# A change to a kernel

A Trainium2 kernel in raw Bass. Each change is traced through the code before it is run; then its result is given, and at the end why.

## The inputs

From the reference program:

~~~python
kernel_name = 'mk_decoder_postln_d1_seqx_r4_5c2a32'
~~~

The reference program's inputs, by name, type and shape:

~~~text
x: float32 [16, 112, 256]
ctx_2048: float32 [16, 375, 512]
mask_BxS2_if0: int32 [16, 375]
L0_attn_W_in: float32 [1024, 256]
L0_attn_conv_w: float32 [512, 4]
L0_attn_conv_b: float32 [512]
L0_attn_log_dt: float32 [512]
L0_attn_log_A_real: float32 [512, 8]
L0_attn_A_imag: float32 [512, 8]
L0_attn_C_re: float32 [512, 8]
L0_attn_C_im: float32 [512, 8]
L0_attn_D: float32 [512]
L0_attn_W_out: float32 [256, 512]
L0_xattn_W_in: float32 [256, 256]
L0_xattn_b_in: float32 [256]
L0_xattn_g_res: float32 [256]
L0_xattn_g_init: float32 [512]
L0_ffn_Wr: float32 [8, 256]
L0_ffn_br: float32 [8]
L0_ffn_W1: float32 [8, 1024, 256]
L0_ffn_b1: float32 [8, 1024]
L0_ffn_W2: float32 [8, 256, 1024]
L0_ffn_b2: float32 [8, 256]
~~~

## The kernel

This version passes the check below. Parts that the changes do not touch are left out, as marked.

~~~python
from contextlib import ExitStack
import math
import numpy as np
import concourse.bass as bass
from concourse import mybir
F32 = mybir.dt.float32
BF16 = mybir.dt.bfloat16
I32 = mybir.dt.int32
ALU = mybir.AluOpType
ACT = mybir.ActivationFunctionType
AX_X = mybir.AxisListType.X
NB, L, D = 16, 112, 256
H, MODES, TAPS = 512, 8, 4
C, PATCHES = 512, 375
NE, FF = 8, 1024
T = NB * L
P = 128
HT = H // P
DT = D // P
FT = FF // P
NC = 4
CB = NB // NC
CW = CB * L
NFFT = 2 * L
PT, PP = 3, 125
LO, LA = 16, L // 16
TILES = (T - NE) // P + NE
TPE = -(-T // P)
EPS = 1e-5
LOGP = -0.001
DECAY = -math.log(-math.expm1(LOGP))
BCOEF = math.exp(LOGP)
MAGIC = 1.5 * 2.0 ** 23
TWO_PI_HI = 6.28125
TWO_PI_LO = 2 * math.pi - TWO_PI_HI
PI_BELOW = 3.1415925
PAST = 1.0e4
def constant_columns():
    t = np.arange(L)
    parts = {}
    def put(name, a):
        full = np.zeros((P, a.shape[1]), np.float32)
        full[:a.shape[0]] = a
        parts[name] = full
    put("ident", np.eye(P))
    put("iota", np.tile(np.arange(P), (P, 1)))
    put("part", np.arange(P)[:, None])
    lags = list(LO * np.arange(LA)) + list(range(LO)) + [0.5]
    put("lags", np.tile(np.array(lags), (P, 1)))
    put("m_half", np.full((P, 1), -0.5))
    put("eps", np.full((P, 1), EPS))
    angle = 2 * np.pi * np.outer(t, t) / NFFT
    cos, sin = np.cos(angle), np.sin(angle)
    nyquist = (-1.0) ** t
# ... lines 55 to 70 left out
    put("seq_first_mT", np.tile(np.arange(NB) * L - T, (P, 1)))
    put("expert_m8", np.tile(np.arange(NE) - NE, (P, NB)))
    not_first = np.ones((NE, NB))
    not_first[:, 0] = 0
    put("seq_reset", np.tile(not_first.ravel(), (P, 1)))
    put("tile_from", np.tile(P * np.arange(TPE), (P, NE)))
    put("tile_no", np.tile(np.arange(TILES).repeat(NE), (P, 1)))
# ... lines 78 to 81 left out
    return at, np.concatenate(list(parts.values()), axis=1)
def need(engine, semaphore, value):
    if not (isinstance(value, int) and value <= 0):
        engine.wait_ge(semaphore, value)
def decoder_layer(nc, ins, out):
    at, _ = constant_columns()
    n_const = max(b for _, b in at.values())
    NLAG = LA + LO + 1
    with ExitStack() as ctx:
        def sb(name, shape, dt=F32):
            return ctx.enter_context(nc.sbuf_tensor(name, shape, dt))
        def sem(name):
            return ctx.enter_context(nc.semaphore(name))
        x2_rows = nc.dram_tensor("x2_rows", (T + 1, D), F32, kind="Internal").ap()
        ps = ctx.enter_context(nc.psum_tensor("ps", [P, 8, 512], F32))
        class Region:
            def __init__(self, tensor, words):
                self.tensor, self.words, self.used = tensor, words, 0
            def cut(self, words, rows=P):
                self.used += words
                assert self.used <= self.words, (self.used, self.words)
                return self.tensor[0:rows, self.used - words:self.used]
        consts = sb("consts", [P, n_const])
        n_early = at["eps"][1]
        def const(name, rows=P):
            a, b = at[name]
            return consts[0:rows, a:b]
# ... lines 109 to 112 left out
        w_x = sb("w_x", [P, DT, D])
        g_res = sb("g_res", [P, DT])
        w_r = sb("w_r", [P, DT, NE])
        b_r = sb("b_r", [L, NE])
        g_init = sb("g_init", [L, D])
# ... lines 118 to 168 left out
        plug = shared[0:L, 0:T]
        decay = shared[0:L + 1, 0:T]
        b2 = shared[:, :].rearrange("p (e d) -> p e d", e=NE)
        N_B = 10176
        stage_b = sb("stage_b", [P, N_B])
        r = Region(stage_b, N_B)
        def two(words, rows=P):
            return r.cut(2 * words, rows).rearrange("p (r n) -> p r n", r=2)
        prod = r.cut(4 * H, L).rearrange("p (s h) -> p s h", s=4)
        y_spec = r.cut(2 * H, L).rearrange("p (s h) -> p s h", s=2)
        z_act, gated = two(HT * L), two(HT * L)
        x_res, x1, x2_sum, x2, ctx_sb = two(D, L), two(D, L), two(D, L), two(D, L), two(C, L)
        late = r.used
        x1_pre = r.cut(D, L)
        x1_t, x2_t = two(DT * L), two(DT * L)
        u = two(D, L + 1)
        decay_b = two(L, L + 1)
        ctx_sq = r.cut(C // 2, L).bitcast(BF16)
        small_b = r.cut(80, L)
        bn = [small_b[:, 0:6], small_b[:, 6:12]]
        mv = [[small_b[:, 12 + 4 * n + 2 * q:14 + 4 * n + 2 * q] for q in range(2)] for n in range(2)]
        nr = [[small_b[:, 20 + 8 * n + 4 * q:24 + 8 * n + 4 * q] for q in range(2)] for n in range(2)]
        cs = [small_b[:, 36 + 4 * q:40 + 4 * q] for q in range(2)]
        rr = [small_b[:, 44 + 4 * q:48 + 4 * q] for q in range(2)]
        r = Region(stage_b, N_B)
        run = stage_b[0:L, late:late + T]
        r = Region(stage_b, N_B)
# ... lines 196 to 217 left out
        f_bn, f_mv, f_nr = r.cut(6), two(2), two(2)
# ... lines 219 to 225 left out
        b_step, ends_ps, ends_sb, hits_set, count_ps = (
            sem(s) for s in ("b_step", "ends_ps", "ends_sb", "hits_set", "count_ps"))
        run_set, plug_set, plug_scan, plug_ready, fall_step, decay_set, decay_kept = (
            sem(s) for s in ("run_set", "plug_set", "plug_scan", "plug_ready", "fall_step", "decay_set",
                             "decay_kept"))
# ... lines 231 to 236 left out
            sem(s) for s in ("dft_ps", "prod_set", "y_set", "z_ps", "z_set", "idft_ps", "gate_set", "out_ps"))
        x_loaded = [sem(f"x_loaded{q}") for q in range(2)]
        c_loaded = [sem(f"c_loaded{q}") for q in range(2)]
        pre_set, bn1_set, mv1_set, nr1_step, r1_set, x1_set = (
            sem(s) for s in ("pre_set", "bn1_set", "mv1_set", "nr1_step", "r1_set", "x1_set"))
        sq_set, cs_step, cs_set, u_set = (sem(s) for s in ("sq_set", "cs_step", "cs_set", "u_set"))
        x1t_ps, x1t_set, cross_ps, sum1_set, sum2_set = (
            sem(s) for s in ("x1t_ps", "x1t_set", "cross_ps", "sum1_set", "sum2_set"))
        bn2_set, mv2_set, nr2_step, r2_set, x2_set = (
            sem(s) for s in ("bn2_set", "mv2_set", "nr2_step", "r2_set", "x2_set"))
        x2_stored = [sem(f"x2_stored{q}") for q in range(2)]
        x2t_ps, x2t_set, logit_ps, logit_set = (
            sem(s) for s in ("x2t_ps", "x2t_set", "logit_ps", "logit_set"))
# ... lines 250 to 257 left out
        fb_set, fs_set, fbn_set, fmv_set, fn_step, fr_set, y_done = (
            sem(s) for s in ("fb_set", "fs_set", "fbn_set", "fmv_set", "fn_step", "fr_set", "y_done"))
        index_set, g_index_set = sem("index_set"), sem("g_index_set")
        PRO, EPI = 6, 4
        F_PRO, F_UNROLL = 4, 4
        F_AHEAD = 3
        def b_steps(engine, step):
            for s in range(PRO):
                step(s // 2, s % 2)
            with engine.Fori(PRO // 2, NB // 2) as pair:
                for q in range(2):
                    step(pair, q)
            for s in range(NB, NB + EPI):
                step(s // 2, s % 2)
        def seq(pair, q, lag):
            par, half = (q - lag) % 2, pair + (q - lag) // 2
            b = 2 * half + par
            if isinstance(b, int) and not 0 <= b < NB:
                return None, par, half
            return b, par, half
        def f_steps(engine, step, finish=None):
            groups = (TPE + 2 - F_PRO) // F_UNROLL
            for s in range(F_PRO):
# ... lines 281 to 286 left out
                def end(tiles):
                    for n in range(s, tiles + 2):
                        step(n // F_UNROLL, n % F_UNROLL, tiles)
                    if finish:
                        finish(tiles)
# ... lines 292 to 300 left out
        def tile_of(group, q, lag, tiles):
            place, g = (q - lag) % F_UNROLL, group + (q - lag) // F_UNROLL
            i = F_UNROLL * g + place
            if isinstance(i, int) and not 0 <= i < tiles:
                return None, place, g
            return i, place, g
        def apart(engine, *waits):
            waits = [(s, v if isinstance(v, int) else engine.snap(v)) for s, v in waits]
            if not all(isinstance(v, int) for _, v in waits):
                engine.wait_ge(loaded["consts"], 16)
            for s, v in waits:
                need(engine, s, v)
        K_PHASE = 7
        block = ctx.enter_context(nc.Block())
        @block.sync
        def _(sp):
# ... lines 317 to 319 left out
            def load_hid(c):
                sp.dma_start(hid_t[:, :, c * CW:(c + 1) * CW], ins["x_t"][:, :, c * CW:(c + 1) * CW])\
                  .then_inc(hid_loaded[c], 16)
# ... lines 323 to 340 left out
            def step(pair, q):
                b, par, half = seq(pair, q, 4)
                if b is not None:
                    sp.wait_ge(x2_set, b + 1)
                    sp.dma_start(x2_rows[bass.ds(b * L, L), :], x2[:, par, :]).then_inc(x2_stored[par], 16)
                b, par, half = seq(pair, q, 1)
                if b is not None:
                    sp.wait_ge(dft_ps, b + 1)
                    sp.dma_start(w2_flat[:, bass.ds(b * H, H)], w2_pieces[:, bass.ds(b * H, H)])\
                      .then_inc(loaded["w2"], 16)
                b, par, half = seq(pair, q, 0)
                if b is None:
                    return
                need(sp, u_set, b - 1)
                sp.dma_start(ctx_sb[:, par, :], ins["ctx"][b, :, :]).then_inc(c_loaded[par], 16)
                need(sp, pre_set, b - 1)
                sp.dma_start(x_res[:, par, :], ins["x"][b, :, :]).then_inc(x_loaded[par], 16)
                if isinstance(b, int) and b == 0:
                    sp.wait_ge(spec_set, HT)
                    sp.wait_ge(xt_ps, HT * NC)
                    sp.wait_ge(loaded["pad"], 16)
                if not isinstance(b, int):
                    sp.wait_ge(decay_set, 1)
                sp.dma_start(w1[:, half, par, :], ins["w1"][:, half, par, :]).then_inc(loaded["w1"], 16)
            b_steps(sp, step)
            sp.wait_ge(out_ps, NB)
            sp.wait_ge(gate_set, NB)
            sp.wait_ge(cross_ps, NB)
            sp.dma_start(shared[:, :], ins["b2"].to_broadcast([P, NE * D])).then_inc(loaded["b2"], 16)
            for e in range(NE // 2, NE):
                if e == NE - 1:
# ... lines 372 to 374 left out
        def _(pool):
            g = nc.gpsimd
            g.memset(ones16[:, :], 1.0).then_inc(ones_set, 1)
            g.memset(pad_row, 0.0).then_inc(pad_set, 1)
            pool.wait_ge(loaded["consts_early"], 16)
            g.tensor_copy(pick, ident[0:LA, 0:LA].unsqueeze(2).to_broadcast([LA, LA, L])).then_inc(pick_set, 1)
            done = 0
            def link(ins_):
                nonlocal done
                done += 1
                ins_.then_inc(k_pool, 1)
                pool.wait_ge(k_pool, done)
            def mul(o, a, b):
                link(g.tensor_tensor(o, a, b, ALU.mult))
            def add(o, a, b):
                link(g.tensor_tensor(o, a, b, ALU.add))
            def sub(o, a, b):
                link(g.tensor_tensor(o, a, b, ALU.subtract))
            def scale(o, a, m, c=0.0):
                link(g.tensor_scalar(o, a, m, c, ALU.mult, ALU.add))
            a_re, a_im, c_re, c_im = (ssm[:, n, :] for n in range(4))
            K = [km[:, n, :] for n in range(24)]
# ... lines 397 to 468 left out
                        modes_c[:, h], modes_a[:, h, a].unsqueeze(1).to_broadcast([P, LO, 2 * MODES]), ALU.mult)
                last.then_inc(k_prod_set, 1)
            m_half = const("m_half", L)
            def rsqrt(o, a, tmp_, chain, count):
                g.tensor_tensor(tmp_, a, const("eps", a.shape[0]), ALU.add).then_inc(chain, 1)
                pool.wait_ge(chain, count + 1)
                return g.tensor_tensor(o, tmp_, m_half[0:o.shape[0]], ALU.pow)
            pool.wait_ge(loaded["consts"], 16)
            g.tensor_copy(tri16[:, :], const("earlier", L)).then_inc(tri_set, 1)
            g.tensor_copy(iota16[:, :], const("iota", L)).then_inc(tri_set, 1)
            def step(pair, q):
                b, par, half = seq(pair, q, 1)
                if b is not None:
                    pool.wait_ge(sq_set, b + 1)
                    need(pool, u_set, b - 1)
                    g.tensor_tensor(cs[par][:, 1:2], cs[par][:, 0:1], const("eps", L), ALU.add).then_inc(cs_step, 1)
                    pool.wait_ge(cs_step, b + 1)
                    g.tensor_tensor(rr[par][:, 0:1], cs[par][:, 1:2], m_half, ALU.pow).then_inc(cs_set, 1)
                b, par, half = seq(pair, q, 0)
                if b is not None:
                    pool.wait_ge(prod_set, b + 1)
                    need(pool, idft_ps, b)
                    g.tensor_tensor(y_spec[:, 0, :], prod[:, 0, :], prod[:, 1, :], ALU.subtract)
                    g.tensor_tensor(y_spec[:, 1, :], prod[:, 2, :], prod[:, 3, :], ALU.add).then_inc(y_set, 1)
                b, par, half = seq(pair, q, 2)
                if b is not None:
                    pool.wait_ge(mv1_set, b + 1)
                    need(pool, x1_set, b - 1)
                    need(pool, sum1_set, b - 1)
                    n_ = nr[0][par]
                    rsqrt(n_[:, 1:2], mv[0][par][:, 1:2], n_[:, 0:1], nr1_step, 5 * b).then_inc(nr1_step, 1)
                    pool.wait_ge(nr1_step, 5 * b + 2)
                    g.tensor_tensor(n_[:, 2:3], mv[0][par][:, 1:2], n_[:, 1:2], ALU.mult).then_inc(nr1_step, 1)
                    pool.wait_ge(nr1_step, 5 * b + 3)
                    g.tensor_tensor(n_[:, 2:3], n_[:, 2:3], n_[:, 1:2], ALU.mult).then_inc(nr1_step, 1)
                    pool.wait_ge(nr1_step, 5 * b + 4)
                    rsqrt(n_[:, 3:4], n_[:, 2:3], n_[:, 0:1], nr1_step, 5 * b + 4).then_inc(r1_set, 1)
                b, par, half = seq(pair, q, 3)
                if b is not None:
                    pool.wait_ge(mv2_set, b + 1)
                    need(pool, x2_set, b - 1)
                    rsqrt(nr[1][par][:, 1:2], mv[1][par][:, 1:2], nr[1][par][:, 0:1], nr2_step, b)\
                        .then_inc(r2_set, 1)
            b_steps(pool, step)
            pool.wait_ge(in_tile_set, 1)
            g.tensor_tensor(token_parts[:, :, 0, :], in_tile,
# ... lines 515 to 518 left out
            def take_index(i, place):
                g.tensor_copy(g_index[:, place, :], token_of[:, bass.ds(i, 1)]).then_inc(g_index_set, 1)
            def gather(place, index):
                g.indirect_dma_start(rows[:, place, :], None, x2_rows, bass.IndirectOffsetOnAxis(
                    ap=index, axis=0)).then_inc(rows_loaded[place], 16)
# ... lines 524 to 527 left out
            def f_step(group, q, tiles=TILES):
# ... lines 529 to 537 left out
                if ahead is not None:
                    pool.wait_ge(g_index_set, ahead - F_AHEAD + 1)
                if i is not None:
                    g.tensor_tensor(f_nr[:, par, 0:1], f_mv[:, par, 1:2], const("eps"), ALU.add).then_inc(fn_step, 1)
                if ahead is not None:
                    gather(a_place, g_index[:, a_place, :])
                if i is not None:
                    pool.wait_ge(fn_step, i + 1)
                    g.tensor_tensor(f_nr[:, par, 1:2], f_nr[:, par, 0:1], m_half_f, ALU.pow).then_inc(fr_set, 1)
                    apart(pool, (y_done, i + 1))
                    g.tensor_copy(f_index[:, par, :], token_of[:, bass.ds(i, 1)]).then_inc(index_set, 1)
                    apart(pool, (index_set, i + 1))
                    g.indirect_dma_start(out, bass.IndirectOffsetOnAxis(
                        ap=f_index[:, par, :], axis=0), y_row[:, par, :], None,
                        bounds_check=last_token, oob_is_err=False).then_inc(rows_out[place], 16)
            def finish(tiles):
                for i in range(tiles + 1, min(tiles + F_AHEAD, TILES)):
                    pool.wait_ge(rows_loaded[i % 4], 16 * (i // 4 + 1))
                for place in range(4):
                    pool.wait_ge(rows_out[place], 16 * len(range(place, tiles, 4)))
            f_steps(pool, f_step, finish)
        @block.scalar
        def _(act):
# ... lines 561 to 570 left out
            def a_step(c, h):
                unit = HT * c + h
                par = h % 2
                act.wait_ge(in_ps, unit + 1)
                need(act, act_x, unit - 1)
                a.activation(conv_acc[:, par, :], ps[:, h, 0:CW], ACT.Copy, scale=conv_w[:, h, TAPS - 1:TAPS])\
                 .then_inc(acc_set, 1)
            def a_silu(unit, h):
                par = h % 2
                act.wait_ge(conv_done, unit + 1)
                need(act, xt_ps, unit - 1)
                a.activation(conv_x[:, par, :], conv_acc[:, par, :], ACT.Silu, bias=conv_b[:, h:h + 1])\
                 .then_inc(act_x, 1)
            def a_move(c, h):
                unit = HT * c + h
                act.wait_ge(xt_ps, unit + 1)
                a.activation(x_time[:, bass.ds(CB * c, CB), h * P:(h + 1) * P],
                             ps[0:L, 4 + h % 2, :].rearrange("p (b h) -> p b h", b=CB), ACT.Copy)\
                 .then_inc(xt_set, 1)
            def a_unit(c, h):
                before = (c, h - 1) if h else (c - 1, HT - 1)
                if not (isinstance(c, int) and before[0] < 0):
                    a_silu(HT * c + h - 1, (h - 1) % HT)
                if not (isinstance(c, int) and (c, h) == (NC - 1, HT - 1)):
                    a_step(*((c, h + 1) if h < HT - 1 else (c + 1, 0)))
                before2 = (c, h - 2) if h >= 2 else (c - 1, h + HT - 2)
                if not (isinstance(c, int) and before2[0] < 0):
                    a_move(*before2)
# ... lines 599 to 620 left out
            for h in range(HT):
                tile = slice(h * P, (h + 1) * P)
                act.wait_ge(kern_ps, h + 1)
                a.activation(kern_t[:, tile], ps[0:L, 4, tile], ACT.Copy).then_inc(kern_sb, 1)
                act.wait_ge(spec_ps, h + 1)
                a.activation(spec[:, :, tile], ps[0:L, 5:8, tile], ACT.Copy).then_inc(spec_set, 1)
            def step(pair, q):
                b, par, half = seq(pair, q, 1)
                if b is not None:
                    act.wait_ge(c_loaded[par], 16 * (half + 1))
                    need(act, cs_set, b - 1)
                    need(act, sq_set, b)
                    a.activation(ctx_sq, ctx_sb[:, par, :], ACT.Square, scale=C ** -0.5, accum_out=cs[par][:, 0:1])\
                     .then_inc(sq_set, 1)
                b, par, half = seq(pair, q, 2)
                if b is not None:
                    act.wait_ge(decay_set, 1)
                    need(act, cross_ps, b - 1)
                    a.activation(decay_b[:, par, :], decay[:, bass.ds(b * L, L)], ACT.Copy).then_inc(decay_kept, 1)
                b, par, half = seq(pair, q, 0)
                if b is not None:
                    act.wait_ge(z_ps, b + 1)
                    need(act, gate_set, b - 1)
                    a.activation(z_act[:, par, :], ps[:, 2, 0:HT * L], ACT.Silu).then_inc(z_set, 1)
                b, par, half = seq(pair, q, 3)
                if b is not None:
                    act.wait_ge(x1t_ps, b + 1)
                    need(act, cross_ps, b - 1)
                    a.activation(x1_t[:, par, :], ps[:, 5, 0:DT * L], ACT.Copy).then_inc(x1t_set, 1)
                b, par, half = seq(pair, q, 4)
                if b is not None:
                    act.wait_ge(x2t_ps, b + 1)
                    need(act, logit_ps, b - 1)
                    a.activation(x2_t[:, par, :], ps[:, 7, 0:DT * L], ACT.Copy).then_inc(x2t_set, 1)
                if isinstance(pair, int) and (pair, q) == (0, 0):
                    act.wait_ge(plug_ready, 2)
                    a.activation(fall, fall, ACT.Exp, scale=-DECAY).then_inc(fall_step, 1)
# ... lines 658 to 673 left out
            def move_rows(i, place):
                par = place % 2
                act.wait_ge(rt_ps, i + 1)
                need(act, ht_ps, i - 1)
                a.activation(rows_t[:, par, :], ps[:, 6, 0:D], ACT.Copy).then_inc(rt_set, 1)
# ... lines 679 to 684 left out
        def _(dve):
# ... lines 686 to 703 left out
            def phase(ins_):
                nonlocal done
                done += 1
                ins_.then_inc(k_phase, 1)
                dve.wait_ge(k_phase, done)
# ... lines 709 to 771 left out
            dve.wait_ge(plug_ready, 1)
            v.tensor_scalar(fall, plug, const("part", L), 0.0, ALU.subtract, ALU.max).then_inc(plug_ready, 1)
            dve.wait_ge(loaded["consts"], 16)
            def normalize(o, src, m, rs):
                return v.tensor_scalar(o, src, m, rs, ALU.subtract, ALU.mult)
            def step(pair, q):
                b, par, half = seq(pair, q, 3)
                if b is not None:
                    dve.wait_ge(r1_set, b + 1)
                    need(dve, x1t_ps, b - 1)
                    need(dve, sum1_set, b - 1)
                    normalize(x1[:, par, :], x1_pre, mv[0][par][:, 0:1], nr[0][par][:, 1:2]).then_inc(x1_set, 1)
                b, par, half = seq(pair, q, 0)
                if b is not None:
                    dve.wait_ge(dft_ps, b + 1)
                    dve.wait_ge(spec_set, HT)
                    need(dve, y_set, b)
                    for n, (x_part, k_part) in enumerate(((0, 0), (1, 1), (0, 1), (1, 2))):
                        last = v.tensor_tensor(prod[:, n, :], ps[0:L, x_part, :], spec[:, k_part, :], ALU.mult)
                    last.then_inc(prod_set, 1)
                b, par, half = seq(pair, q, 4)
                if b is not None:
                    dve.wait_ge(r2_set, b + 1)
                    need(dve, x2t_ps, b - 1)
                    need(dve, x2_stored[par], 16 * half)
                    normalize(x2[:, par, :], x2_sum[:, par, :], mv[1][par][:, 0:1], nr[1][par][:, 1:2])\
                        .then_inc(x2_set, 1)
                b, par, half = seq(pair, q, 2)
                if b is not None:
                    dve.wait_ge(cs_set, b + 1)
                    dve.wait_ge(b_step, 6 + DT + 1)
                    need(dve, cross_ps, b - 1)
                    v.scalar_tensor_tensor(u[0:L, par, :], ctx_sb[:, par, 0:D], rr[par][:, 0:1], g_init[:, :],
                                           ALU.mult, ALU.mult).then_inc(u_set, 1)
                b, par, half = seq(pair, q, 1)
                if b is not None:
                    dve.wait_ge(idft_ps, b + 1)
# ... lines 809 to 813 left out
                if b is not None:
                    dve.wait_ge(out_ps, b + 1)
                    dve.wait_ge(x_loaded[par], 16 * (half + 1))
                    need(dve, x1_set, b)
                    v.tensor_tensor(x1_pre, ps[0:L, 4, 0:D], x_res[:, par, :], ALU.add).then_inc(pre_set, 1)
                    dve.wait_ge(pre_set, b + 1)
                    v.bn_stats(bn[0], x1_pre).then_inc(bn1_set, 1)
                    apart(dve, (bn1_set, b + 1), (r1_set, b - 1))
                    v.bn_aggr(mv[0][par], bn[0]).then_inc(mv1_set, 1)
                b, par, half = seq(pair, q, 3)
                if b is not None:
                    dve.wait_ge(cross_ps, b + 1)
                    dve.wait_ge(x1_set, b + 1)
                    need(dve, x2_set, b - 1)
                    s2 = x2_sum[:, par, :]
                    v.scalar_tensor_tensor(s2, ps[0:L, 6, 0:D], nr[0][par][:, 3:4], x1[:, par, :],
                                           ALU.mult, ALU.add).then_inc(sum1_set, 1)
                    dve.wait_ge(sum1_set, b + 1)
                    v.tensor_tensor(s2, s2, ps[0:L, 6, D:2 * D], ALU.add).then_inc(sum2_set, 1)
                    dve.wait_ge(sum2_set, b + 1)
                    v.bn_stats(bn[1], s2).then_inc(bn2_set, 1)
                    apart(dve, (bn2_set, b + 1), (r2_set, b - 1))
                    v.bn_aggr(mv[1][par], bn[1]).then_inc(mv2_set, 1)
                b, par, half = seq(pair, q, 4)
                if b is not None:
# ... lines 839 to 841 left out
                if isinstance(pair, int) and (pair, q) == (0, 0):
                    dve.wait_ge(loaded["small"], 16 * 9)
                    for k in range(DT):
                        v.tensor_scalar(w_x[:, k, :], w_x[:, k, :], g_res[:, k:k + 1], None, ALU.mult).then_inc(b_step, 1)
                    v.tensor_scalar(g_init[:, :], g_init[:, :], BCOEF, None, ALU.mult).then_inc(b_step, 1)
                if isinstance(pair, int) and (pair, q) == (0, 1):
                    dve.wait_ge(fall_step, 1)
# ... lines 849 to 852 left out
            def link(ins_):
                nonlocal done
                done += 1
                ins_.then_inc(r_step, 1)
                dve.wait_ge(r_step, done)
# ... lines 858 to 916 left out
            def take_w1(i, place):
                e = dve.value_load(tile_expert[0:1, bass.ds(i, 1)], min_val=0, max_val=NE - 1)
                need(dve, ht_ps, i - 1)
                v.tensor_copy(w1_now[place % 2], w1[:, e, :, :]).then_inc(w1_now_set, 1)
# ... lines 921 to 950 left out
        def _(pe):
# ... lines 952 to 958 left out
            def a_in(c, h):
                unit = HT * c + h
                need(pe, conv_done, unit - HT + 1)
                for k in range(DT):
                    last_ = m.matmul(ps[:, h, 0:CW], w_in[:, k, h * P:(h + 1) * P],
                                     hid_t[:, k, bass.ds(c * CW, CW)], start=(k == 0), stop=(k == DT - 1))
                last_.then_inc(in_ps, 1)
            def a_turn(unit, h):
                pe.wait_ge(act_x, unit + 1)
                need(pe, xt_set, unit - 1)
                for b in range(CB):
                    last_ = m.transpose(ps[0:L, 4 + h % 2, b * P:(b + 1) * P],
                                        conv_x[:, h % 2, b * L:(b + 1) * L], ident)
                last_.then_inc(xt_ps, 1)
            def a_unit(c, h):
                a_in(c, h)
                a_turn(HT * c + h - 2, (h - 2) % HT)
# ... lines 976 to 1002 left out
            def transform(pair, q):
                b, par, half = seq(pair, q, 0)
                if b is not None:
                    need(pe, prod_set, b)
                    m.matmul(ps[0:L, 0, :], const("f_re", L), x_time[:, b, :], start=True, stop=True)
                    m.matmul(ps[0:L, 1, :], const("f_im", L), x_time[:, b, :], start=True, stop=True)\
                     .then_inc(dft_ps, 1)
            def gate_input(pair, q):
                b, par, half = seq(pair, q, 0)
                if b is not None:
                    need(pe, z_set, b)
                    for h in range(HT):
                        for k in range(DT):
                            last_ = m.matmul(ps[:, 2, h * L:(h + 1) * L], w_in[:, k, H + h * P:H + (h + 1) * P],
                                             hid_t[:, k, bass.ds(b * L, L)], start=(k == 0), stop=(k == DT - 1))
                    last_.then_inc(z_ps, 1)
            def turn_kernel(h):
                pe.wait_ge(k_sum, 2 * (h + 1))
                m.transpose(ps[0:L, 4, h * P:(h + 1) * P], kern[:, h, :], ident).then_inc(kern_ps, 1)
            def kernel_spectrum(h):
                tile = slice(h * P, (h + 1) * P)
                pe.wait_ge(kern_sb, h + 1)
                need(pe, spec_set, h)
                for s, name in enumerate(("f_re", "f_im0", "f_d")):
                    last = m.matmul(ps[0:L, 5 + s, tile], const(name, L), kern_t[:, tile], start=True, stop=True)
                last.then_inc(spec_ps, 1)
# ... lines 1029 to 1042 left out
            def step(pair, q):
                if not (isinstance(pair, int) and (pair, q) == (0, 0)):
                    for part in ((gate_input, transform) if isinstance(pair, int) and (pair, q) == (0, 1)
                                 else (transform, gate_input)):
                        part(pair, q)
                b, par, half = seq(pair, q, 1)
                if b is not None:
                    pe.wait_ge(y_set, b + 1)
                    need(pe, gate_set, b)
                    for h in range(HT):
                        for s, name in enumerate(("g_re", "g_im")):
                            last_ = m.matmul(ps[:, 3, h * L:(h + 1) * L], y_spec[:, s, h * P:(h + 1) * P],
                                             const(name, L), start=(s == 0), stop=(s == 1))
                    last_.then_inc(idft_ps, 1)
                b, par, half = seq(pair, q, 3)
                if b is not None:
                    pe.wait_ge(x1_set, b + 1)
                    need(pe, x1t_set, b)
                    for k in range(DT):
                        last_ = m.transpose(ps[:, 5, k * L:(k + 1) * L], x1[:, par, k * P:(k + 1) * P],
                                            ident[0:L, 0:L])
                    last_.then_inc(x1t_ps, 1)
                b, par, half = seq(pair, q, 2)
                if b is not None:
                    pe.wait_ge(gate_set, b + 1)
                    need(pe, pre_set, b)
                    for h in range(HT):
                        last_ = m.matmul(ps[0:L, 4, 0:D], gated[:, par, h * L:(h + 1) * L], w_out[:, h, :],
                                         start=(h == 0), stop=(h == HT - 1))
                    last_.then_inc(out_ps, 1)
                b, par, half = seq(pair, q, 4)
                if b is not None:
                    pe.wait_ge(x2_set, b + 1)
                    need(pe, x2t_set, b)
                    need(pe, logit_set, b)
                    for k in range(DT):
                        last_ = m.transpose(ps[:, 7, k * L:(k + 1) * L], x2[:, par, k * P:(k + 1) * P],
                                            ident[0:L, 0:L])
                    last_.then_inc(x2t_ps, 1)
                b, par, half = seq(pair, q, 3)
                if b is not None:
                    pe.wait_ge(x1t_set, b + 1)
                    pe.wait_ge(b_step, 6 + DT + 1)
                    need(pe, sum2_set, b)
                    for k in range(DT):
                        m.matmul(ps[0:L, 6, 0:D], x1_t[:, par, k * L:(k + 1) * L], w_x[:, k, :],
                                 start=(k == 0), stop=(k == DT - 1))
                    pe.wait_ge(u_set, b + 1)
                    pe.wait_ge(decay_kept, b + 1)
                    m.matmul(ps[0:L, 6, D:2 * D], decay_b[:, par, :], u[:, par, :], start=True, stop=True)\
                     .then_inc(cross_ps, 1)
                b, par, half = seq(pair, q, 4)
                if b is not None:
                    pe.wait_ge(x2t_set, b + 1)
                    for k in range(DT):
                        last_ = m.matmul(ps[0:L, 7, 256:256 + NE], x2_t[:, par, k * L:(k + 1) * L], w_r[:, k, :],
                                         start=(k == 0), stop=(k == DT - 1))
                    last_.then_inc(logit_ps, 1)
            b_steps(pe, step)
            pe.wait_ge(ones_set, 1)
# ... lines 1103 to 1113 left out
            def turn_rows(i, place, gr):
                pe.wait_ge(rows_loaded[place], 16 * (gr + 1))
                need(pe, rt_set, i)
                for k in range(DT):
                    last_ = m.transpose(ps[:, 6, k * P:(k + 1) * P], rows[:, place, k * P:(k + 1) * P], ident)
                last_.then_inc(rt_ps, 1)
# ... lines 1120 to 1150 left out
def kernel(**inputs):
# ... lines 1152 to 1156 left out
    def rows(x, tiles):
        return x.reshape(tiles, P, *x.shape[1:]).swapaxes(0, 1)
# ... lines 1159 to 1187 left out
    for name, x in laid.items():
        x = _np.ascontiguousarray(x)
        arrays[f"in_{name}"] = x
        ins[name] = nc.dram_tensor(f"in_{name}", x.shape, _mybir.dt.from_np(x.dtype), kind="ExternalInput").ap()
    out = nc.dram_tensor("out_0", (T, D), F32, kind="ExternalOutput").ap()
# ... lines 1193 to 1196 left out
~~~

## The check

Each version is built for the chip and then run in the instruction-level simulator with its race detector on. The run must end, and the outputs must be finite and agree with the reference within bounds. A version can fail by a data race, a semaphore race, a deadlock, NaN or inf, wrong values, a read of memory that it has not written, or a refusal by the build. The simulator fills memory that was never written with NaN and refuses most reads of bytes that still belong to an earlier tile. The race detector takes semaphore waits and drains, with what follows from them, as order. Queue order serves between TensorE's matmuls and transposes, except in the row-tile case below; on another engine it does not order a compute instruction's write after an earlier compute instruction's read, whatever the distance. It also counts as data races, when nothing orders them, two engines on one PSUM bank and 32-partition quadrant, reads included; two matmuls from different row tiles of one tiling mode into one bank and quadrant; and two Pool instructions in which different Q7 cores both read or both write the same 16 partitions, the cores being counted from each operand's start partition. A wait on an engine's compute instruction covers its earlier compute instructions. Most reads of SBUF or PSUM bytes last written under another tensor's name are refused, padding included.

## Change 1, to the kernel above

~~~diff
--- before.py
+++ after.py
@@ -27,6 +27,7 @@
 TILES = (T - NE) // P + NE
 TPE = -(-T // P)
 EPS = 1e-5
+EPS_R = EPS * EPS / (1 + EPS)
 LOGP = -0.001
 DECAY = -math.log(-math.expm1(LOGP))
 BCOEF = math.exp(LOGP)
@@ -48,7 +49,7 @@
     lags = list(LO * np.arange(LA)) + list(range(LO)) + [0.5]
     put("lags", np.tile(np.array(lags), (P, 1)))
     put("m_half", np.full((P, 1), -0.5))
-    put("eps", np.full((P, 1), EPS))
+    put("eps", np.tile(np.array([EPS, EPS_R]), (P, 1)))
     angle = 2 * np.pi * np.outer(t, t) / NFFT
     cos, sin = np.cos(angle), np.sin(angle)
     nyquist = (-1.0) ** t
@@ -169,7 +170,7 @@
         plug = shared[0:L, 0:T]
         decay = shared[0:L + 1, 0:T]
         b2 = shared[:, :].rearrange("p (e d) -> p e d", e=NE)
-        N_B = 10176
+        N_B = 10960
         stage_b = sb("stage_b", [P, N_B])
         r = Region(stage_b, N_B)
         def two(words, rows=P):
@@ -179,17 +180,19 @@
         z_act, gated = two(HT * L), two(HT * L)
         x_res, x1, x2_sum, x2, ctx_sb = two(D, L), two(D, L), two(D, L), two(D, L), two(C, L)
         late = r.used
-        x1_pre = r.cut(D, L)
+        x1_pre, x1_r = two(D, L), two(D, L)
         x1_t, x2_t = two(DT * L), two(DT * L)
         u = two(D, L + 1)
         decay_b = two(L, L + 1)
         ctx_sq = r.cut(C // 2, L).bitcast(BF16)
-        small_b = r.cut(80, L)
-        bn = [small_b[:, 0:6], small_b[:, 6:12]]
-        mv = [[small_b[:, 12 + 4 * n + 2 * q:14 + 4 * n + 2 * q] for q in range(2)] for n in range(2)]
-        nr = [[small_b[:, 20 + 8 * n + 4 * q:24 + 8 * n + 4 * q] for q in range(2)] for n in range(2)]
-        cs = [small_b[:, 36 + 4 * q:40 + 4 * q] for q in range(2)]
-        rr = [small_b[:, 44 + 4 * q:48 + 4 * q] for q in range(2)]
+        small_b = r.cut(80, L + 1)
+        bn = [small_b[0:L, 0:6], small_b[0:L, 6:12]]
+        mv = [[small_b[0:L, 12 + 4 * n + 2 * q:14 + 4 * n + 2 * q] for q in range(2)] for n in range(2)]
+        nr = [[small_b[0:L, 20 + 8 * n + 4 * q:24 + 8 * n + 4 * q] for q in range(2)] for n in range(2)]
+        cs = small_b[0:L, 36:38]
+        cs_eps = small_b[0:L, 38:40]
+        rr = small_b[:, 44:46]
+        ve = [small_b[0:L, 46 + 4 * q:49 + 4 * q] for q in range(2)]
         r = Region(stage_b, N_B)
         run = stage_b[0:L, late:late + T]
         r = Region(stage_b, N_B)
@@ -237,11 +240,12 @@
             sem(s) for s in ("dft_ps", "prod_set", "y_set", "z_ps", "z_set", "idft_ps", "gate_set", "out_ps"))
         x_loaded = [sem(f"x_loaded{q}") for q in range(2)]
         c_loaded = [sem(f"c_loaded{q}") for q in range(2)]
-        pre_set, bn1_set, mv1_set, nr1_step, r1_set, x1_set = (
-            sem(s) for s in ("pre_set", "bn1_set", "mv1_set", "nr1_step", "r1_set", "x1_set"))
-        sq_set, cs_step, cs_set, u_set = (sem(s) for s in ("sq_set", "cs_step", "cs_set", "u_set"))
-        x1t_ps, x1t_set, cross_ps, sum1_set, sum2_set = (
-            sem(s) for s in ("x1t_ps", "x1t_set", "cross_ps", "sum1_set", "sum2_set"))
+        pre_set, bn1_set, mv1_set, nr1_step, r1_set, x1r_set, x1_set = (
+            sem(s) for s in ("pre_set", "bn1_set", "mv1_set", "nr1_step", "r1_set", "x1r_set", "x1_set"))
+        sq_set, cs_step, cs_set, u_set, one_set = (
+            sem(s) for s in ("sq_set", "cs_step", "cs_set", "u_set", "one_set"))
+        x1t_ps, x1t_set, cross_ps, sum2_set = (
+            sem(s) for s in ("x1t_ps", "x1t_set", "cross_ps", "sum2_set"))
         bn2_set, mv2_set, nr2_step, r2_set, x2_set = (
             sem(s) for s in ("bn2_set", "mv2_set", "nr2_step", "r2_set", "x2_set"))
         x2_stored = [sem(f"x2_stored{q}") for q in range(2)]
@@ -262,12 +266,7 @@
         F_PRO, F_UNROLL = 4, 4
         F_AHEAD = 3
         def b_steps(engine, step):
-            for s in range(PRO):
-                step(s // 2, s % 2)
-            with engine.Fori(PRO // 2, NB // 2) as pair:
-                for q in range(2):
-                    step(pair, q)
-            for s in range(NB, NB + EPI):
+            for s in range(NB + EPI):
                 step(s // 2, s % 2)
         def seq(pair, q, lag):
             par, half = (q - lag) % 2, pair + (q - lag) // 2
@@ -352,6 +351,7 @@
                 if b is None:
                     return
                 need(sp, u_set, b - 1)
+                need(sp, sq_set, b - 1)
                 sp.dma_start(ctx_sb[:, par, :], ins["ctx"][b, :, :]).then_inc(c_loaded[par], 16)
                 need(sp, pre_set, b - 1)
                 sp.dma_start(x_res[:, par, :], ins["x"][b, :, :]).then_inc(x_loaded[par], 16)
@@ -359,7 +359,7 @@
                     sp.wait_ge(spec_set, HT)
                     sp.wait_ge(xt_ps, HT * NC)
                     sp.wait_ge(loaded["pad"], 16)
-                if not isinstance(b, int):
+                if b >= PRO:
                     sp.wait_ge(decay_set, 1)
                 sp.dma_start(w1[:, half, par, :], ins["w1"][:, half, par, :]).then_inc(loaded["w1"], 16)
             b_steps(sp, step)
@@ -376,6 +376,7 @@
             g = nc.gpsimd
             g.memset(ones16[:, :], 1.0).then_inc(ones_set, 1)
             g.memset(pad_row, 0.0).then_inc(pad_set, 1)
+            g.memset(small_b, 1.0).then_inc(one_set, 1)
             pool.wait_ge(loaded["consts_early"], 16)
             g.tensor_copy(pick, ident[0:LA, 0:LA].unsqueeze(2).to_broadcast([LA, LA, L])).then_inc(pick_set, 1)
             done = 0
@@ -469,21 +470,18 @@
                         modes_c[:, h], modes_a[:, h, a].unsqueeze(1).to_broadcast([P, LO, 2 * MODES]), ALU.mult)
                 last.then_inc(k_prod_set, 1)
             m_half = const("m_half", L)
-            def rsqrt(o, a, tmp_, chain, count):
-                g.tensor_tensor(tmp_, a, const("eps", a.shape[0]), ALU.add).then_inc(chain, 1)
-                pool.wait_ge(chain, count + 1)
-                return g.tensor_tensor(o, tmp_, m_half[0:o.shape[0]], ALU.pow)
             pool.wait_ge(loaded["consts"], 16)
             g.tensor_copy(tri16[:, :], const("earlier", L)).then_inc(tri_set, 1)
             g.tensor_copy(iota16[:, :], const("iota", L)).then_inc(tri_set, 1)
+            pool.wait_ge(one_set, 1)
             def step(pair, q):
                 b, par, half = seq(pair, q, 1)
-                if b is not None:
+                if b is not None and par == 1:
                     pool.wait_ge(sq_set, b + 1)
-                    need(pool, u_set, b - 1)
-                    g.tensor_tensor(cs[par][:, 1:2], cs[par][:, 0:1], const("eps", L), ALU.add).then_inc(cs_step, 1)
-                    pool.wait_ge(cs_step, b + 1)
-                    g.tensor_tensor(rr[par][:, 0:1], cs[par][:, 1:2], m_half, ALU.pow).then_inc(cs_set, 1)
+                    need(pool, decay_kept, b - 1)
+                    g.tensor_tensor(cs_eps, cs, const("eps", L)[:, 0:1].to_broadcast([L, 2]), ALU.add).then_inc(cs_step, 1)
+                    pool.wait_ge(cs_step, half + 1)
+                    g.tensor_tensor(rr[0:L, :], cs_eps, m_half.to_broadcast([L, 2]), ALU.pow).then_inc(cs_set, 1)
                 b, par, half = seq(pair, q, 0)
                 if b is not None:
                     pool.wait_ge(prod_set, b + 1)
@@ -492,23 +490,24 @@
                     g.tensor_tensor(y_spec[:, 1, :], prod[:, 2, :], prod[:, 3, :], ALU.add).then_inc(y_set, 1)
                 b, par, half = seq(pair, q, 2)
                 if b is not None:
+                    mean, var, n_ = mv[0][par][:, 0:1], mv[0][par][:, 1:2], nr[0][par]
                     pool.wait_ge(mv1_set, b + 1)
                     need(pool, x1_set, b - 1)
-                    need(pool, sum1_set, b - 1)
-                    n_ = nr[0][par]
-                    rsqrt(n_[:, 1:2], mv[0][par][:, 1:2], n_[:, 0:1], nr1_step, 5 * b).then_inc(nr1_step, 1)
-                    pool.wait_ge(nr1_step, 5 * b + 2)
-                    g.tensor_tensor(n_[:, 2:3], mv[0][par][:, 1:2], n_[:, 1:2], ALU.mult).then_inc(nr1_step, 1)
-                    pool.wait_ge(nr1_step, 5 * b + 3)
-                    g.tensor_tensor(n_[:, 2:3], n_[:, 2:3], n_[:, 1:2], ALU.mult).then_inc(nr1_step, 1)
-                    pool.wait_ge(nr1_step, 5 * b + 4)
-                    rsqrt(n_[:, 3:4], n_[:, 2:3], n_[:, 0:1], nr1_step, 5 * b + 4).then_inc(r1_set, 1)
+                    g.tensor_tensor(ve[par][:, 0:2], var.to_broadcast([L, 2]), const("eps", L), ALU.add).then_inc(nr1_step, 1)
+                    pool.wait_ge(nr1_step, 2 * b + 1)
+                    g.tensor_tensor(n_[:, 0:2], ve[par][:, 0:2], m_half.to_broadcast([L, 2]), ALU.pow).then_inc(nr1_step, 1)
+                    apart(pool, (nr1_step, 2 * b + 2))
+                    g.tensor_scalar(n_[:, 2:4], n_[:, 0:2], mean, -1.0, ALU.mult, ALU.mult).then_inc(r1_set, 1)
                 b, par, half = seq(pair, q, 3)
                 if b is not None:
+                    mean, var, n_ = mv[1][par][:, 0:1], mv[1][par][:, 1:2], nr[1][par]
                     pool.wait_ge(mv2_set, b + 1)
                     need(pool, x2_set, b - 1)
-                    rsqrt(nr[1][par][:, 1:2], mv[1][par][:, 1:2], nr[1][par][:, 0:1], nr2_step, b)\
-                        .then_inc(r2_set, 1)
+                    g.tensor_tensor(ve[par][:, 2:3], var, const("eps", L)[:, 0:1], ALU.add).then_inc(nr2_step, 1)
+                    pool.wait_ge(nr2_step, 2 * b + 1)
+                    g.tensor_tensor(n_[:, 0:1], ve[par][:, 2:3], m_half, ALU.pow).then_inc(nr2_step, 1)
+                    apart(pool, (nr2_step, 2 * b + 2))
+                    g.tensor_scalar(n_[:, 1:2], n_[:, 0:1], mean, -1.0, ALU.mult, ALU.mult).then_inc(r2_set, 1)
             b_steps(pool, step)
             pool.wait_ge(in_tile_set, 1)
             g.tensor_tensor(token_parts[:, :, 0, :], in_tile,
@@ -538,7 +537,7 @@
                 if ahead is not None:
                     pool.wait_ge(g_index_set, ahead - F_AHEAD + 1)
                 if i is not None:
-                    g.tensor_tensor(f_nr[:, par, 0:1], f_mv[:, par, 1:2], const("eps"), ALU.add).then_inc(fn_step, 1)
+                    g.tensor_tensor(f_nr[:, par, 0:1], f_mv[:, par, 1:2], const("eps")[:, 0:1], ALU.add).then_inc(fn_step, 1)
                 if ahead is not None:
                     gather(a_place, g_index[:, a_place, :])
                 if i is not None:
@@ -625,18 +624,38 @@
                 act.wait_ge(spec_ps, h + 1)
                 a.activation(spec[:, :, tile], ps[0:L, 5:8, tile], ACT.Copy).then_inc(spec_set, 1)
             def step(pair, q):
+                b, par, half = seq(pair, q, 3)
+                if b is not None:
+                    act.wait_ge(r1_set, b + 1)
+                    need(act, x1t_ps, b - 1)
+                    need(act, sum2_set, b - 1)
+                    a.activation(x1_r[:, par, :], x1_pre[:, par, :], ACT.Identity, scale=nr[0][par][:, 1:2],
+                                 bias=nr[0][par][:, 3:4]).then_inc(x1r_set, 1)
+                    a.activation(x1[:, par, :], x1_pre[:, par, :], ACT.Identity, scale=nr[0][par][:, 0:1],
+                                 bias=nr[0][par][:, 2:3]).then_inc(x1_set, 1)
+                b, par, half = seq(pair, q, 4)
+                if b is not None:
+                    act.wait_ge(r2_set, b + 1)
+                    need(act, x2t_ps, b - 1)
+                    need(act, x2_stored[par], 16 * half)
+                    a.activation(x2[:, par, :], x2_sum[:, par, :], ACT.Identity, scale=nr[1][par][:, 0:1],
+                                 bias=nr[1][par][:, 1:2]).then_inc(x2_set, 1)
                 b, par, half = seq(pair, q, 1)
                 if b is not None:
+                    if isinstance(b, int) and b == 0:
+                        act.wait_ge(one_set, 1)
                     act.wait_ge(c_loaded[par], 16 * (half + 1))
-                    need(act, cs_set, b - 1)
+                    need(act, cs_set, half)
                     need(act, sq_set, b)
-                    a.activation(ctx_sq, ctx_sb[:, par, :], ACT.Square, scale=C ** -0.5, accum_out=cs[par][:, 0:1])\
+                    a.activation(ctx_sq, ctx_sb[:, par, :], ACT.Square, scale=C ** -0.5, accum_out=cs[:, par:par + 1])\
                      .then_inc(sq_set, 1)
                 b, par, half = seq(pair, q, 2)
                 if b is not None:
                     act.wait_ge(decay_set, 1)
+                    act.wait_ge(cs_set, half + 1)
                     need(act, cross_ps, b - 1)
-                    a.activation(decay_b[:, par, :], decay[:, bass.ds(b * L, L)], ACT.Copy).then_inc(decay_kept, 1)
+                    a.activation(decay_b[:, par, :], decay[:, bass.ds(b * L, L)], ACT.Copy, scale=rr[:, par:par + 1])\
+                     .then_inc(decay_kept, 1)
                 b, par, half = seq(pair, q, 0)
                 if b is not None:
                     act.wait_ge(z_ps, b + 1)
@@ -775,12 +794,6 @@
             def normalize(o, src, m, rs):
                 return v.tensor_scalar(o, src, m, rs, ALU.subtract, ALU.mult)
             def step(pair, q):
-                b, par, half = seq(pair, q, 3)
-                if b is not None:
-                    dve.wait_ge(r1_set, b + 1)
-                    need(dve, x1t_ps, b - 1)
-                    need(dve, sum1_set, b - 1)
-                    normalize(x1[:, par, :], x1_pre, mv[0][par][:, 0:1], nr[0][par][:, 1:2]).then_inc(x1_set, 1)
                 b, par, half = seq(pair, q, 0)
                 if b is not None:
                     dve.wait_ge(dft_ps, b + 1)
@@ -789,20 +802,12 @@
                     for n, (x_part, k_part) in enumerate(((0, 0), (1, 1), (0, 1), (1, 2))):
                         last = v.tensor_tensor(prod[:, n, :], ps[0:L, x_part, :], spec[:, k_part, :], ALU.mult)
                     last.then_inc(prod_set, 1)
-                b, par, half = seq(pair, q, 4)
-                if b is not None:
-                    dve.wait_ge(r2_set, b + 1)
-                    need(dve, x2t_ps, b - 1)
-                    need(dve, x2_stored[par], 16 * half)
-                    normalize(x2[:, par, :], x2_sum[:, par, :], mv[1][par][:, 0:1], nr[1][par][:, 1:2])\
-                        .then_inc(x2_set, 1)
                 b, par, half = seq(pair, q, 2)
                 if b is not None:
-                    dve.wait_ge(cs_set, b + 1)
+                    dve.wait_ge(c_loaded[par], 16 * (half + 1))
                     dve.wait_ge(b_step, 6 + DT + 1)
                     need(dve, cross_ps, b - 1)
-                    v.scalar_tensor_tensor(u[0:L, par, :], ctx_sb[:, par, 0:D], rr[par][:, 0:1], g_init[:, :],
-                                           ALU.mult, ALU.mult).then_inc(u_set, 1)
+                    v.tensor_tensor(u[0:L, par, :], ctx_sb[:, par, 0:D], g_init[:, :], ALU.mult).then_inc(u_set, 1)
                 b, par, half = seq(pair, q, 1)
                 if b is not None:
                     dve.wait_ge(idft_ps, b + 1)
@@ -814,10 +819,10 @@
                 if b is not None:
                     dve.wait_ge(out_ps, b + 1)
                     dve.wait_ge(x_loaded[par], 16 * (half + 1))
-                    need(dve, x1_set, b)
-                    v.tensor_tensor(x1_pre, ps[0:L, 4, 0:D], x_res[:, par, :], ALU.add).then_inc(pre_set, 1)
+                    need(dve, x1_set, b - 1)
+                    v.tensor_tensor(x1_pre[:, par, :], ps[0:L, 4, 0:D], x_res[:, par, :], ALU.add).then_inc(pre_set, 1)
                     dve.wait_ge(pre_set, b + 1)
-                    v.bn_stats(bn[0], x1_pre).then_inc(bn1_set, 1)
+                    v.bn_stats(bn[0], x1_pre[:, par, :]).then_inc(bn1_set, 1)
                     apart(dve, (bn1_set, b + 1), (r1_set, b - 1))
                     v.bn_aggr(mv[0][par], bn[0]).then_inc(mv1_set, 1)
                 b, par, half = seq(pair, q, 3)
@@ -826,10 +831,7 @@
                     dve.wait_ge(x1_set, b + 1)
                     need(dve, x2_set, b - 1)
                     s2 = x2_sum[:, par, :]
-                    v.scalar_tensor_tensor(s2, ps[0:L, 6, 0:D], nr[0][par][:, 3:4], x1[:, par, :],
-                                           ALU.mult, ALU.add).then_inc(sum1_set, 1)
-                    dve.wait_ge(sum1_set, b + 1)
-                    v.tensor_tensor(s2, s2, ps[0:L, 6, D:2 * D], ALU.add).then_inc(sum2_set, 1)
+                    v.tensor_tensor(s2, ps[0:L, 6, 0:D], x1[:, par, :], ALU.add).then_inc(sum2_set, 1)
                     dve.wait_ge(sum2_set, b + 1)
                     v.bn_stats(bn[1], s2).then_inc(bn2_set, 1)
                     apart(dve, (bn2_set, b + 1), (r2_set, b - 1))
@@ -842,7 +844,8 @@
                 if isinstance(pair, int) and (pair, q) == (0, 0):
                     dve.wait_ge(loaded["small"], 16 * 9)
                     for k in range(DT):
-                        v.tensor_scalar(w_x[:, k, :], w_x[:, k, :], g_res[:, k:k + 1], None, ALU.mult).then_inc(b_step, 1)
+                        v.tensor_scalar(w_x[:, k, :], w_x[:, k, :], g_res[:, k:k + 1], (1 + EPS) ** -0.5, ALU.mult, ALU.mult)\
+                         .then_inc(b_step, 1)
                     v.tensor_scalar(g_init[:, :], g_init[:, :], BCOEF, None, ALU.mult).then_inc(b_step, 1)
                 if isinstance(pair, int) and (pair, q) == (0, 1):
                     dve.wait_ge(fall_step, 1)
@@ -1056,10 +1059,10 @@
                     last_.then_inc(idft_ps, 1)
                 b, par, half = seq(pair, q, 3)
                 if b is not None:
-                    pe.wait_ge(x1_set, b + 1)
+                    pe.wait_ge(x1r_set, b + 1)
                     need(pe, x1t_set, b)
                     for k in range(DT):
-                        last_ = m.transpose(ps[:, 5, k * L:(k + 1) * L], x1[:, par, k * P:(k + 1) * P],
+                        last_ = m.transpose(ps[:, 5, k * L:(k + 1) * L], x1_r[:, par, k * P:(k + 1) * P],
                                             ident[0:L, 0:L])
                     last_.then_inc(x1t_ps, 1)
                 b, par, half = seq(pair, q, 2)
@@ -1086,10 +1089,10 @@
                     need(pe, sum2_set, b)
                     for k in range(DT):
                         m.matmul(ps[0:L, 6, 0:D], x1_t[:, par, k * L:(k + 1) * L], w_x[:, k, :],
-                                 start=(k == 0), stop=(k == DT - 1))
+                                 start=(k == 0), stop=False)
                     pe.wait_ge(u_set, b + 1)
                     pe.wait_ge(decay_kept, b + 1)
-                    m.matmul(ps[0:L, 6, D:2 * D], decay_b[:, par, :], u[:, par, :], start=True, stop=True)\
+                    m.matmul(ps[0:L, 6, 0:D], decay_b[:, par, :], u[:, par, :], start=False, stop=True)\
                      .then_inc(cross_ps, 1)
                 b, par, half = seq(pair, q, 4)
                 if b is not None:
~~~

### Trace

**Step 1. Hunks in order.**
1. `EPS_R` is added, and `eps` grows from one column to two.
2. `N_B` goes 10176 to 10960. `x1_pre` is doubled, `x1_r` is new and `small_b` has 113 rows. `cs`, `cs_eps`, `rr` and `ve` are cut anew.
3. Semaphores: `x1r_set` and `one_set` are added, `sum1_set` is removed.
4. `b_steps` is fully unrolled.
5. SP: a `sq_set` wait before the `ctx_sb` load, and `b >= PRO`.
6. Pool: memset of `small_b`, paired rsqrt of `cs`, new norm 1 and norm 2 chains, `eps` sliced in `f_step`.
7. ACT: writes `x1_r`, `x1`, `x2`; `cs` is an accumulator pair; `decay_b` is scaled by `rr`.
8. DVE: both normalizations go, `u` loses `rr`, `x1_pre` is indexed by `par`, one sum instead of two, `w_x` is scaled by `(1+EPS)**-0.5`.
9. PE: transposes `x1_r`; the cross product accumulates in bank 6, columns 0:256.

**Step 2. Layout.** prod 2048, y_spec 1024, z_act and gated 1792, four D pairs 2048, ctx_sb 1024: `late` = 7936. Then x1_pre to 8448, x1_r to 8960, x1_t to 9408, x2_t to 9856, u to 10368, decay_b to 10592, ctx_sq to 10848, small_b to 10928, under 10960. In `small_b`: bn 0:12, mv 12:20, nr 20:36, cs 36:38, cs_eps 38:40, rr 44:46, ve 46:49 and 50:53. Nothing overlaps. `stage_b` grows 3136 bytes per partition; the full SBUF total cannot be formed, as other allocations are left out.

**Step 3. Does the early memset meet `run`?** `run` covers 7936 to 9728 and `small_b` starts at 10848, so it does not. x1_pre, x1_r, x1_t and x2_t lie over `run`. Their first writes come at steps 2 to 4, after DVE's `decay` work, because ACT's `x1_r` write waits on `r1_set`, downstream of DVE's `pre_set`. Other early users of `stage_b`, if any, are in omitted lines.

**Step 4. Is the memset ordered with later writers?** Pool waits `one_set, 1` before its steps and ACT waits it at b = 0. DVE first writes bn after `out_ps`, which descends from `y_set`, a later Pool instruction; a wait on that covers the memset. Row 112 of `rr` stays 1.0 since pow writes `rr[0:L, :]`. ACT reads `rr[:, par:par+1]` with 113 rows after `cs_set`. Every byte read is written, under `stage_b`.

**Step 5. Pair handshake on `cs`.** ACT b=0 and b=1 need `cs_set >= 0`. Pool at b=1 waits `sq_set >= 2`, adds, waits `cs_step >= 1`, pows: `cs_set` = 1. ACT b=2 and 3 need `cs_set >= 1`, so overwriting cs follows Pool's read. Pool b=3 needs `decay_kept >= 2`, so `rr` was read for b=0 and 1. Those reads waited `cs_set >= 1`, which also orders the `cs_eps` rewrite after the old pow. Middle, b=7: `sq_set >= 8`, `decay_kept >= 6`, `cs_step >= 4`. Last, b=15: 16, 14, 8. The counts agree.

**Step 6. Can the pairing deadlock?** In step 2, ACT's decay for b=0 waits `cs_set >= 1`, which needs the square of b=1. That square comes earlier in ACT's same step, and Pool's lag 1 part opens its step. In step 3, b=1 needs `cs_set >= 1`, already there. ACT's new leading blocks at step s wait for `r1_set` of s-3 and `r2_set` of s-4, both from Pool step s-1. Those rest on DVE and PE step s-1, and PE's `x1r_set` of s-4 comes from ACT step s-1. SP at step s waits for u and pre of s-2, while ctx of s is first needed at step s+1. In the tail, s=19, ACT needs `r2_set >= 16`, from Pool step 18. No cycle appears.

**Step 7. `ctx_sb` and `c_loaded`.** DVE now waits `c_loaded[par]` rather than `cs_set`, so u no longer implies the square is finished. The added `need(sp, sq_set, b - 1)` covers that reader. The load of b+2 also needs `u_set >= b+1`, so neither wait can be met by a later DMA's partial increments.

**Step 8. Norm 1 chain.** Per b, `nr1_step` rises by 2: waits 2b+1 and 2b+2 (1, 2; 15, 16; 31, 32). `ve` is rewritten after its pow was waited on. `nr` rewritten at b needs `x1_set >= b-1`, which covers ACT's two reads for b-2, the x1_r one included. `mv` rewritten by bn_aggr needs `r1_set >= b-1`, and r1 is Pool's last reader of mean.

**Step 9. Is single `bn[0]` still safe?** The wait `x1_set, b` became b-1, so it no longer covers bn_aggr of b-1. DVE queue order does not order bn_stats(b) after that read. But `dve.wait_ge(pre_set, b + 1)` waits on a DVE instruction issued after that bn_aggr, and a wait covers earlier ones. The same holds for `bn[1]` through `sum2_set`. This suspicion closes.

**Step 10. Other reuse.** x1_pre[par] is overwritten after `x1_set >= b-1`, so b-2 was read. x1_r is guarded by `x1t_ps >= b-1`, x1 by `sum2_set >= b-1`, x2_sum by `x2_set >= b-1`, x2 by `x2t_ps` and `x2_stored`. Norm 2 counts are also 2 per b; its ve column and nr columns follow the same pattern.

**Step 11. Bank 6.** The first matmul has start=True, clearing that bank's bits in the written quadrants; the second of k and the decay matmul accumulate in the same columns. PE issues only waits between them, no other group. The Trainium skill's PSUM page states that a matmul without the first flag adds where the bit is set, and all three write the same 112 by 256 outputs. DVE reads after `cross_ps`, PE rewrites after `sum2_set >= b`. No collision.

**Step 12. Algebra.** Twice normalized scale: r1·r2 = 1/sqrt(v(1+e)+e²) = (1+e)^-0.5 · (v+e²/(1+e))^-0.5. That is `EPS_R` with the factor moved to `w_x`. Biases are -mean times each rs. Moving rr from u's rows to decay's rows leaves the contraction unchanged; row 112 was unscaled before and is scaled by 1 now. The accumulator output was never cleared between slots in the passing code, so the 1.0 fill is overwritten.

**Step 13. Legality.** Pool operands are SBUF and start at partition 0, so cores agree. ACT takes [P,1] scale and bias, as the ScalarE page allows. DVE's sum has one PSUM input. `b >= PRO` sees ints, since the loop is static; it holds for b 6..15, the former loop range. The semaphore count rises by one; the total is not visible.

**Step 14. Forecast.** No fault was found. The riskiest access is the `bn[0]` rewrite, closed by the `pre_set, b + 1` wait; next is `rr`, closed by `decay_kept, b - 1`. The remaining doubt is omitted lines: SBUF total and other `stage_b` users. The version should pass.

Verdict before the run: it passes the check (chance of passing: 85 in 100).

### Result

The version passed the check. It also gave the right result on a Trainium2 chip.

## Why change 1 passed

A near version failed with a data race:

~~~text
RaceCondition: Single-core race (core 0)
WRITE(stage_b) without proper synchronization with prior op READ(stage_b) which is Activation instruction #73, but this WRITE is only synchronized with Activation instructions through #72. The current op is SDMA packets on HWDGE queue of SP (qSPDynamicHW) engines 0,1,2,3,4,5,6,7,8,9,10,11,12,13,14,15 (#31 on engine 0).
Prior Instruction I-1287 : ACT Activation wait:S[c_loaded0]>=16 out=[dt.bfloat16@stage_b_set+21184:[[21920, 112], [1, 512]], dt.float32@stage_b_set+10884:[[10960, 112], [1, 1]]] in=[dt.float32@stage_b_set+6912:[[10960, 112], [1, 512]], 0, 0.04419417382415922, 0] func=ActivationFunctionType.Square  update:S[sq_set]++1
[cut]
~~~

From that version to this one:

~~~diff
--- before.py
+++ after.py
@@ -352,4 +352,5 @@
                     return
                 need(sp, u_set, b - 1)
+                need(sp, sq_set, b - 1)
                 sp.dma_start(ctx_sb[:, par, :], ins["ctx"][b, :, :]).then_inc(c_loaded[par], 16)
                 need(sp, pre_set, b - 1)
~~~

The place most likely to break is the reuse of `ctx_sb`. Two engines read a slot: ACT's Square and DVE's `u`. Before the change, DVE waited `cs_set` before `u`, and Pool raised `cs_set` only after `sq_set`. SP's `need(sp, u_set, b - 1)` therefore covered both readers. Now DVE waits `c_loaded[par]` instead, so `u_set` >= 1 says nothing about the Square of b = 0. `need(sp, sq_set, b - 1)` restores that order: the load of b = 2 waits `u_set` >= 1 and `sq_set` >= 1.

The near version differs by that one line. Its message names a READ by a `Square` that waited `c_loaded0` >= 16. Its input starts at word 6912 of `stage_b`: slot 0 of `ctx_sb`, for b = 0. The unsynchronized WRITE is an SDMA on SP's queue, so it is likely the load for b = 2. It was ordered only through Activation #72, one short of the Square, #73.

The deciding rule is the check's: semaphore waits, and what follows from them, give order. The message applies it to this read and write. The Trainium skill also describes the engines as independent processors that synchronize only through semaphores. The passing version gave the right result on the chip; the near version there is not run.

The trace in hindsight. Step 7 decided it: it names the reader that `u_set` no longer covers and the line that now covers it. The recounts agree: `ctx_sb` starts at 6912 and `cs` at 10848 + 36 = 10884, both as in the near version's message; the Pool waits for b = 15 are 16, 14 and 8. Step 14 ranked the `bn[0]` rewrite and `rr` as riskiest, although the near version broke at `ctx_sb`. Steps 2, 3 and 13 left open the SBUF total, other early users of `stage_b` and the semaphore total, all resting on left-out lines. The pass settles that the build accepts the space and semaphores, and that the check finds no race with other `stage_b` users.

To carry over. When a change removes a wait from one reader of a DMA-filled buffer, list every reader on every engine and check that the refill still waits for each, directly or through another semaphore.
